# A change to a kernel

A Trainium2 kernel in raw Bass. Each change is traced through the code before it is run; then its result is given, and at the end why.

## The kernel

This version passes the check below.

~~~python
from contextlib import ExitStack
import concourse.bass as bass
from concourse import mybir
P = 128
F32 = mybir.dt.float32
F32R = mybir.dt.float32r
I32 = mybir.dt.int32
ALU = mybir.AluOpType
ACT = mybir.ActivationFunctionType
ONE_HOT = (4, 13, 18, 19, 21, 22, 23, 5, 6, 8)
ROWS = 125
def feature_order(feats):
    return [f for f in range(feats) if f not in ONE_HOT] + list(ONE_HOT)
def chunking(feats):
    half = (feats - 1) // 2
    per_chunk = -(-feats // 3)
    return half, per_chunk
def w1_rows(feats, dense):
    half, per_chunk = chunking(feats)
    order = feature_order(feats)
    pairs = feats * (feats - 1) // 2
    rows = []
    for i in range(feats):
        rows.append(pairs + i if i < dense else -2 if i == dense else -1)
        for k in range(1, half + 1):
            a, b = sorted((order[i], order[(i + k) % feats]))
            rows.append(b * (b - 1) // 2 + a)
    return rows
def dlrm_tower(nc, dense, idx_rows, ids_hot, tables, w1, w2, b2, w3, y):
    T, FEATS = idx_rows.shape[1:]
    D = tables[0].shape[1]
    DENSE = dense.shape[2]
    KR, KC, H1 = w1.shape
    C2 = w3.shape[1]
    H2 = C2 * P
    C1 = H1 // P
    TILE = P
    HALF, PER_CHUNK = chunking(FEATS)
    assert D == P and FEATS == 2 * HALF + 1 and KC * PER_CHUNK == FEATS and KR == PER_CHUNK * (HALF + 1)
    GATHERED = [f for f in range(FEATS) if f not in ONE_HOT]
    GF = len(GATHERED)
    O = len(ONE_HOT)
    QUAD = 4
    QUADS = -(-GF // QUAD)
    EB = 2
    HT = 2
    HALVES = T // HT
    HN = HT * TILE
    TB = 2 * HT
    PITCH = 28
    CH = [tables[f].shape[0] // ROWS for f in ONE_HOT]
    KINDS = sorted(set(CH))
    AT = [sum(CH[:o]) for o in range(O + 1)]
    GROUP = 2
    GROUPS = [c // GROUP for c in CH]
    SLOTS = 6
    LOOK = 1
    IDS = 7
    BANKS = 3
    J = 4
    GROUPS32 = TILE // J
    PER_BANK = GROUPS32 // 2
    WRAP = HALF
    FROWS = FEATS + WRAP
    YB = 2
    assert all(tables[f].shape[0] == ROWS * c and c % GROUP == 0 for f, c in zip(ONE_HOT, CH))
    assert SLOTS >= LOOK * max(GROUPS)
    SPLIT = 112
    RAW = max(CH) * D
    RAWS = HT * TILE * PITCH // RAW
    def quad(q):
        return range(q * QUAD, min(GF, (q + 1) * QUAD))
    def plan(t):
        h, odd = divmod(t, HT)
        last = t == T - 1
        hots = []
        if h + 1 < HALVES:
            first = O * 2 // 5
            hots = [("hot", h + 1, o) for o in (range(first, O) if odd else range(first))]
        parts = 2 if last else 4 if odd else 3
        dots = []
        if t > 0:
            cuts = [GROUPS32 * i // parts for i in range(parts + 1)]
            dots = [("dots", t - 1, a, b) for a, b in zip(cuts, cuts[1:])]
        rest = [(kind, t - 2) for kind in ("flat", "layer1", "layer2", "layer3")] if t > 1 else []
        held = 0 if odd else QUADS - 2
        out = []
        for q in range(QUADS):
            if t > 0:
                out.append(("quad", t, q))
            out += dots[q:q + 1]
            if last and q == 1:
                out += rest[1:]
            elif last and q == 2:
                out += [("ring", t - 1), ("flat", t - 1)]
            elif last and q == 3:
                out += [(kind, t - 1) for kind in ("layer1", "layer2", "layer3")]
            elif not last or q == 0:
                out += rest[q:q + 1]
            if q >= held:
                a, b = q - held, QUADS - held
                out += hots[len(hots) * a // b:len(hots) * (a + 1) // b]
        if t > 0 and not last:
            out.append(("ring", t - 1))
        return out
    HOT0 = [("hot", 0, o) for o in range(O)]
    START = []
    for q in range(QUADS):
        START += HOT0[O * q // QUADS:O * (q + 1) // QUADS] + [("quad", 0, q)]
    END = [("dots", T - 1, 0, GROUPS32), ("ring", T - 1)]
    END += [(kind, T - 1) for kind in ("flat", "layer1", "layer2", "layer3")]
    ORDER = START + [step for t in range(T) for step in plan(t)] + END
    USE = {step: u for u, step in enumerate(step for step in ORDER if step[0] in ("quad", "hot"))}
    TURNED = {step: i + 1 for i, step in enumerate(s for s in USE if s[0] == "quad")}
    HOTS = [step for step in USE if step[0] == "hot"]
    BEFORE = [0]
    for _, _, o in HOTS:
        BEFORE.append(BEFORE[-1] + GROUPS[o])
    READ = {step: n for n, step in enumerate(HOTS)}
    ctx = ExitStack()
    with ctx:
        def sb(name, shape, dt=F32):
            return ctx.enter_context(nc.sbuf_tensor(name, shape, dt))
        def ps(name, shape):
            return ctx.enter_context(nc.psum_tensor(name, shape, F32))
        def sem(name):
            return ctx.enter_context(nc.semaphore(name))
        idx = sb("idx", [P, T, FEATS], I32)
        dense_sb = sb("dense_sb", [P, T, DENSE])
        emb = sb("emb", [P, EB, GF, D])
        tbl = sb("tbl", [P, 2, AT[O], D], F32R)
        ids = sb("ids", [P, IDS, HN], I32)
        one_hot = sb("one_hot", [P, SLOTS, GROUP, HN], F32R)
        row_i = sb("row_i", [P, len(KINDS), max(CH)], I32)
        row_of = sb("row_of", [P, len(KINDS), max(CH)])
        embT = sb("embT", [P, TB, TILE, PITCH])
        flat = sb("flat", [P, FROWS, 32])
        pairs = sb("pairs", [P, 2, FEATS, HALF + 1])
        flatT = sb("flatT", [P, 2, KC, TILE])
        h1T = sb("h1T", [P, C1, TILE])
        h2T = sb("h2T", [P, C2, TILE])
        y_sb = sb("y_sb", [1, 2, YB * TILE])
        w1_sb = sb("w1_sb", [P, KC, H1])
        w2_sb = sb("w2_sb", [P, C1, H2])
        w3_sb = sb("w3_sb", [P, C2])
        b2_sb = sb("b2_sb", [P, C2])
        ident = sb("ident", [P, P])
        embT_feats = embT[:, :, :, :].rearrange("p t c f -> p t f c")
        raw_space = embT[:, HT:TB, :, :].rearrange("p t c f -> p (t c f)")
        def raw(o, a, b):
            return raw_space[a:b, o % RAWS * RAW:o % RAWS * RAW + CH[o] * D]
        embT_ps = [ps(f"embT_ps{i}", [P, 512]) for i in range(BANKS)]
        gram_ps = ps("gram_ps", [P, 2, 512])
        flat_ps = ps("flat_ps", [P, 512])
        h1_ps = ps("h1_ps", [P, 512])
        out_ps = ps("out_ps", [P, 512])
        def by_column(c0, c1):
            view = gram_ps[:, :, 0:PER_BANK * FEATS].rearrange("p b (g c) -> p c b g", c=FEATS)
            return view[:, c0:c1, :, :]
        def ring():
            whole = flat[:, :, :]
            return bass.AP(whole.tensor, whole.offset + 32, [list(whole.ap[0]), [33, FEATS], [32, HALF]])
        ident_zeroed = sem("ident_zeroed")
        ident_ready = sem("ident_ready")
        rows_numbered = sem("rows_numbered")
        rows_ready = sem("rows_ready")
        gram_zeroed = sem("gram_zeroed")
        idx_first = sem("idx_first")
        idx_rest = sem("idx_rest")
        staged = [sem(f"staged{o}") for o in range(O)]
        high_ready = sem("high_ready")
        low_ready = sem("low_ready")
        ids_loaded = [sem(f"ids_loaded{b}") for b in range(IDS)]
        hot_built = sem("hot_built")
        hot_used = sem("hot_used")
        weights_loaded = sem("weights_loaded")
        dense_loaded = sem("dense_loaded")
        gathered = [[sem(f"gathered{b}_{q}") for q in range(QUADS)] for b in range(EB)]
        turned = sem("turned")
        embT_ready = sem("embT_ready")
        dotted = sem("dotted")
        flat_filled = sem("flat_filled")
        dense_placed = sem("dense_placed")
        pairs_ready = sem("pairs_ready")
        flat_turned = sem("flat_turned")
        flatT_ready = sem("flatT_ready")
        h1_summed = sem("h1_summed")
        h1_ready = sem("h1_ready")
        h2_summed = sem("h2_summed")
        h2_ready = sem("h2_ready")
        y_summed = sem("y_summed")
        y_ready = sem("y_ready")
        y_stored = [sem(f"y_stored{b}") for b in range(2)]
        WEIGHTS = 16 * 4
        block = ctx.enter_context(nc.Block())
        def store(sp, b):
            sp.wait_ge(y_ready, YB * (b + 1))
            sp.dma_start(y[b * YB * TILE:(b + 1) * YB * TILE, :].rearrange("n a -> a n"),
                         y_sb[0:1, b % 2, :]).then_inc(y_stored[b % 2], 16)
        @block.sync
        def _(sp):
            def load_ids(n):
                _, h, o = HOTS[n]
                if n >= IDS:
                    sp.wait_ge(hot_built, BEFORE[n - IDS + 1])
                src = ids_hot[o:o + 1, h * HN:(h + 1) * HN].to_broadcast([P, HN])
                sp.dma_start(ids[:, n % IDS, :], src).then_inc(ids_loaded[n % IDS], 16)
            def load_table(o):
                if o >= RAWS:
                    sp.wait_ge(low_ready, o - RAWS + 1)
                rows = tables[ONE_HOT[o]].rearrange("(p c) d -> p (c d)", p=ROWS)
                for a, b in ((0, SPLIT), (SPLIT, ROWS)):
                    sp.dma_start(raw(o, a, b), rows[a:b, :]).then_inc(staged[o], 16)
            sp.dma_start(idx[:, 0, :], idx_rows[:, 0, :]).then_inc(idx_first, 16)
            for o in range(O):
                load_table(o)
                load_ids(o)
                if o == 2:
                    sp.dma_start(idx[:, 1:T, :], idx_rows[:, 1:T, :]).then_inc(idx_rest, 16)
            sp.dma_start(dense_sb[:, :, :], dense).then_inc(dense_loaded, 16)
            sp.dma_start(w1_sb[0:KR, :, :], w1).then_inc(weights_loaded, 16)
            sp.dma_start(w2_sb[:, :, :], w2.rearrange("(k p) n -> p k n", p=P)).then_inc(weights_loaded, 16)
            sp.dma_start(w3_sb[:, :], w3).then_inc(weights_loaded, 16)
            sp.dma_start(b2_sb[:, :], b2).then_inc(weights_loaded, 16)
            stored = 0
            for n in range(O, len(HOTS)):
                if HOTS[n][1] - 1 >= stored + 3:
                    store(sp, stored)
                    stored += 1
                load_ids(n)
            for b in range(stored, T // YB):
                store(sp, b)
            for b in range(2):
                sp.wait_ge(y_stored[b], 16 * (T // YB // 2))
        @block.gpsimd
        def _(pool):
            pool.memset(ident[:, :], 0.0).then_inc(ident_zeroed, 1)
            pool.wait_ge(ident_zeroed, 1)
            pool.affine_select(out=ident[:, :], in_=ident[:, :], compare_op=ALU.not_equal, fill=1.0, base=0,
                               pattern=[[-1, P]], channel_multiplier=1).then_inc(ident_ready, 1)
            for i, c in enumerate(KINDS):
                pool.iota(row_i[:, i, 0:c], pattern=[[1, c]], base=0, channel_multiplier=c).then_inc(rows_numbered, 1)
            for t in range(T):
                if t == 0:
                    pool.wait_ge(idx_first, 16)
                elif t == 1:
                    pool.wait_ge(idx_rest, 16)
                for q in range(QUADS):
                    if t >= EB:
                        pool.wait_ge(turned, TURNED["quad", t - EB, q])
                    for s in quad(q):
                        f = GATHERED[s]
                        pool.indirect_dma_start(
                            emb[:, t % EB, s, :], None, tables[f][:, :],
                            bass.IndirectOffsetOnAxis(ap=idx[:, t, f:f + 1], axis=0),
                        ).then_inc(gathered[t % EB][q], 16)
        @block.tensor
        def _(pe):
            def bank_of(step):
                u = USE[step]
                if u >= BANKS:
                    pe.wait_ge(embT_ready, u - BANKS + 1)
                return embT_ps[u % BANKS]
            def read_table(h, o):
                out = bank_of(("hot", h, o))
                if h == 0:
                    pe.wait_ge(low_ready, o + 1)
                for i in range(GROUPS[o]):
                    k = BEFORE[READ["hot", h, o]] + i
                    pe.wait_ge(hot_built, k + 1)
                    for c in range(GROUP):
                        chunk = i * GROUP + c
                        for part in range(2):
                            mm = pe.matmul(out[:, 0:HN], tbl[0:ROWS, part, AT[o] + chunk, :],
                                           one_hot[0:ROWS, k % SLOTS, c, :],
                                           start=(chunk == 0 and part == 0),
                                           stop=(chunk == CH[o] - 1 and part == 1))
                    mm.then_inc(hot_used, 1)
            def turn(t, q):
                pe.wait_ge(gathered[t % EB][q], 16 * len(quad(q)) * (t // EB + 1))
                out = bank_of(("quad", t, q))
                for i, s in enumerate(quad(q)):
                    mm = pe.transpose(out[:, i * P:(i + 1) * P], emb[:, t % EB, s, :], ident[:, :])
                mm.then_inc(turned, 1)
            def dots(t, first, end):
                if first == 0:
                    uses = [USE["quad", t, QUADS - 1], USE["hot", t // HT, O - 1]]
                    pe.wait_ge(embT_ready, max(uses) + 1)
                    if t == 0:
                        pe.wait_ge(gram_zeroed, 1)
                    else:
                        pe.wait_ge(flat_filled, 2 * t)
                for g in range(first, end):
                    b, at = divmod(g, PER_BANK)
                    for j in range(J):
                        rows = embT[:, t % TB, j * GROUPS32 + g, 0:FEATS]
                        mm = pe.matmul(gram_ps[32 * j:32 * j + FEATS, b, at * FEATS:(at + 1) * FEATS], rows, rows,
                                       start=True, stop=True)
                if end == GROUPS32:
                    mm.then_inc(dotted, 1)
            def turn_flat(t):
                pe.wait_ge(pairs_ready, t + 1)
                pe.wait_ge(dense_placed, t + 1)
                if t > 0:
                    pe.wait_ge(flatT_ready, t)
                rows = pairs[:, t % 2, :, :].rearrange("p i n -> p (i n)")
                for k in range(KC):
                    mm = pe.transpose(flat_ps[0:KR, k * TILE:(k + 1) * TILE], rows[:, k * KR:(k + 1) * KR], ident[:, :])
                mm.then_inc(flat_turned, 1)
            def layer1(t):
                pe.wait_ge(flatT_ready, t + 1)
                if t == 0:
                    pe.wait_ge(weights_loaded, WEIGHTS)
                else:
                    pe.wait_ge(h1_ready, t)
                for c in range(C1):
                    for k in range(KC):
                        mm = pe.matmul(h1_ps[:, c * TILE:(c + 1) * TILE], w1_sb[0:KR, k, c * P:(c + 1) * P],
                                       flatT[0:KR, t % 2, k, :], start=(k == 0), stop=(k == KC - 1))
                mm.then_inc(h1_summed, 1)
            def layer2(t):
                pe.wait_ge(h1_ready, t + 1)
                if t > 0:
                    pe.wait_ge(y_ready, t)
                for c in range(C2):
                    for k in range(C1):
                        mm = pe.matmul(out_ps[:, c * TILE:(c + 1) * TILE], w2_sb[:, k, c * P:(c + 1) * P],
                                       h1T[:, k, :], start=(k == 0), stop=(k == C1 - 1))
                mm.then_inc(h2_summed, 1)
            def layer3(t):
                pe.wait_ge(h2_ready, C2 * (t + 1))
                for k in range(C2):
                    mm = pe.matmul(out_ps[0:1, C2 * TILE:(C2 + 1) * TILE], w3_sb[:, k:k + 1], h2T[:, k, :],
                                   start=(k == 0), stop=(k == C2 - 1))
                mm.then_inc(y_summed, 1)
            pe.wait_ge(ident_ready, 1)
            for kind, *of in ORDER:
                if kind == "quad":
                    turn(*of)
                elif kind == "hot":
                    read_table(*of)
                elif kind == "dots":
                    dots(*of)
                elif kind == "flat":
                    turn_flat(*of)
                elif kind == "layer1":
                    layer1(*of)
                elif kind == "layer2":
                    layer2(*of)
                elif kind == "layer3":
                    layer3(*of)
        @block.vector
        def _(dve):
            def split_low(o):
                dve.wait_ge(high_ready, o + 1)
                dve.tensor_tensor(tbl[0:ROWS, 1, AT[o]:AT[o + 1], :],
                                  raw(o, 0, ROWS).rearrange("p (c d) -> p c d", d=D),
                                  tbl[0:ROWS, 0, AT[o]:AT[o + 1], :].bitcast(F32),
                                  ALU.subtract).then_inc(low_ready, 1)
            def build(n):
                _, _, o = HOTS[n]
                dve.wait_ge(ids_loaded[n % IDS], 16 * (n // IDS + 1))
                for i in range(GROUPS[o]):
                    k = BEFORE[n] + i
                    if k >= SLOTS:
                        dve.wait_ge(hot_used, k - SLOTS + 1)
                    for c in range(GROUP):
                        chunk = i * GROUP + c
                        done = dve.tensor_scalar(one_hot[0:ROWS, k % SLOTS, c, :], ids[0:ROWS, n % IDS, :],
                                                 row_of[0:ROWS, KINDS.index(CH[o]), chunk:chunk + 1], None,
                                                 ALU.is_equal)
                    done.then_inc(hot_built, 1)
            def place_dense(t):
                if t == 0:
                    dve.wait_ge(dense_loaded, 16)
                if t >= 2:
                    dve.wait_ge(flat_turned, t - 1)
                dve.tensor_copy(pairs[:, t % 2, 0:DENSE, 0], dense_sb[:, t, :]).then_inc(dense_placed, 1)
            def fill_flat(t):
                dve.wait_ge(dotted, t + 1)
                if t > 0:
                    dve.wait_ge(pairs_ready, t)
                dve.transpose(flat[:, 0:FEATS, :], by_column(0, FEATS)).then_inc(flat_filled, 1)
                dve.transpose(flat[:, FEATS:FROWS, :], by_column(0, WRAP)).then_inc(flat_filled, 1)
            dve.memset(pairs[:, :, DENSE + 1:FEATS, 0], 0.0)
            dve.memset(pairs[:, :, DENSE:DENSE + 1, 0], 1.0)
            dve.memset(gram_ps[:, :, :], 0.0).then_inc(gram_zeroed, 1)
            dve.wait_ge(rows_numbered, len(KINDS))
            for i, c in enumerate(KINDS):
                dve.tensor_copy(row_of[:, i, 0:c], row_i[:, i, 0:c]).then_inc(rows_ready, 1)
            dve.wait_ge(rows_ready, len(KINDS))
            for o in range(O):
                split_low(o)
                build(o)
            for kind, *of in ORDER:
                if kind == "hot" and READ["hot", of[0], of[1]] + LOOK >= O:
                    n = READ["hot", of[0], of[1]] + LOOK
                    if n < len(HOTS):
                        build(n)
                elif kind == "dots" and of[2] == GROUPS32:
                    fill_flat(of[0])
                    place_dense(of[0])
        @block.scalar
        def _(act):
            def split_high(o):
                act.wait_ge(staged[o], 32)
                act.copy(tbl[0:ROWS, 0, AT[o]:AT[o + 1], :],
                         raw(o, 0, ROWS).rearrange("p (c d) -> p c d", d=D)).then_inc(high_ready, 1)
            def copy_hot(h, o):
                n = READ["hot", h, o]
                if h == 1:
                    act.wait_ge(low_ready, O)
                elif h > 1:
                    act.wait_ge(dotted, HT * (h - 1))
                act.wait_ge(hot_used, BEFORE[n + 1])
                at = h % 2 * HT
                act.copy(embT_feats[:, at:at + HT, GF + o, :],
                         embT_ps[USE["hot", h, o] % BANKS][:, 0:HN].rearrange("p (t c) -> p t c", t=HT),
                         ).then_inc(embT_ready, 1)
            def copy_quad(t, q):
                n = len(quad(q))
                act.wait_ge(turned, TURNED["quad", t, q])
                act.copy(embT_feats[:, t % TB, quad(q)[0]:quad(q)[0] + n, :],
                         embT_ps[USE["quad", t, q] % BANKS][:, 0:n * P].rearrange("p (f c) -> p f c", f=n),
                         ).then_inc(embT_ready, 1)
            def copy_ring(t):
                act.wait_ge(flat_filled, 2 * (t + 1))
                if t >= 2:
                    act.wait_ge(flat_turned, t - 1)
                act.copy(pairs[:, t % 2, :, 1:HALF + 1], ring()).then_inc(pairs_ready, 1)
            def copy_flat(t):
                act.wait_ge(flat_turned, t + 1)
                act.copy(flatT[0:KR, t % 2, :, :],
                         flat_ps[0:KR, 0:KC * TILE].rearrange("p (k c) -> p k c", k=KC)).then_inc(flatT_ready, 1)
            def relu1(t):
                act.wait_ge(h1_summed, t + 1)
                act.activation(h1T[:, :, :], h1_ps[:, 0:C1 * TILE].rearrange("p (k c) -> p k c", k=C1),
                               ACT.Relu).then_inc(h1_ready, 1)
            def relu2(t):
                act.wait_ge(h2_summed, t + 1)
                if t == 0:
                    act.wait_ge(weights_loaded, WEIGHTS)
                for c in range(C2):
                    act.activation(h2T[:, c, :], out_ps[:, c * TILE:(c + 1) * TILE], ACT.Relu,
                                   bias=b2_sb[:, c:c + 1]).then_inc(h2_ready, 1)
            def copy_y(t):
                act.wait_ge(y_summed, t + 1)
                b = t // YB
                if b >= 2:
                    act.wait_ge(y_stored[b % 2], 16 * (b // 2))
                act.copy(y_sb[0:1, b % 2, t % YB * TILE:(t % YB + 1) * TILE],
                         out_ps[0:1, C2 * TILE:(C2 + 1) * TILE]).then_inc(y_ready, 1)
            ahead = 1
            split_high(0)
            for kind, *of in ORDER:
                if kind == "hot" and ahead < O:
                    split_high(ahead)
                    ahead += 1
                if kind == "quad":
                    copy_quad(*of)
                elif kind == "hot":
                    copy_hot(*of)
                elif kind == "ring":
                    copy_ring(*of)
                elif kind == "flat":
                    copy_flat(*of)
                elif kind == "layer1":
                    relu1(*of)
                elif kind == "layer2":
                    relu2(*of)
                elif kind == "layer3":
                    copy_y(*of)
def kernel(**inputs):
    import numpy as np
    import concourse.bacc as bacc
    from concourse.bass_utils import run_bass_kernel_spmd
    arrays = {name: np.ascontiguousarray(a) for name, a in inputs.items()}
    batch, feats = arrays["ids"].shape
    ids, dense = arrays.pop("ids"), arrays.pop("dense_ctx")
    arrays["idx_rows"] = np.ascontiguousarray(ids.reshape(-1, P, feats).transpose(1, 0, 2))
    arrays["ids_hot"] = np.ascontiguousarray(ids.T[list(ONE_HOT)])
    arrays["dense_rows"] = np.ascontiguousarray(dense.reshape(-1, P, dense.shape[1]).transpose(1, 0, 2))
    w1, b1 = arrays.pop("W_top1"), arrays.pop("b_top1")
    rows = np.concatenate([w1, np.zeros_like(b1)[None], b1[None]])
    half, per_chunk = chunking(feats)
    order = [len(w1) if r == -1 else len(w1) + 1 if r == -2 else r for r in w1_rows(feats, dense.shape[1])]
    arrays["W1_ring"] = np.ascontiguousarray(
        rows[order].reshape(-1, per_chunk * (half + 1), w1.shape[1]).transpose(1, 0, 2))
    for name in ("b_top2", "W_top3"):
        arrays[name] = np.ascontiguousarray(arrays[name].reshape(-1, P).T)
    nc = bacc.Bacc("TRN2", target_bir_lowering=False, num_devices=1)
    ap = {name: nc.dram_tensor(f"in_{name}", a.shape, mybir.dt.from_np(a.dtype), kind="ExternalInput").ap()
          for name, a in arrays.items()}
    y = nc.dram_tensor("out_y", (batch, 1), F32, kind="ExternalOutput").ap()
    dlrm_tower(nc, ap["dense_rows"], ap["idx_rows"], ap["ids_hot"], [ap[f"tbl_{f}"] for f in range(feats)],
               ap["W1_ring"], ap["W_top2"], ap["b_top2"], ap["W_top3"], y)
    r = run_bass_kernel_spmd(nc, [{f"in_{name}": a for name, a in arrays.items()}], core_ids=[0])
    return r.results[0]["out_y"]
~~~

## The check

Each version is built for the chip and then run in the instruction-level simulator with its race detector on. The run must end, and the outputs must be finite and agree with the reference within bounds. A version can fail by a data race, a semaphore race, a deadlock, NaN or inf, wrong values, a read of memory that it has not written, or a refusal by the build. The simulator fills memory that was never written with NaN and refuses most reads of bytes that still belong to an earlier tile. The race detector takes semaphore waits and drains, with what follows from them, as order. Queue order serves between TensorE's matmuls and transposes, except in the row-tile case below; on another engine it does not order a compute instruction's write after an earlier compute instruction's read, whatever the distance. It also counts as data races, when nothing orders them, two engines on one PSUM bank and 32-partition quadrant, reads included; two matmuls from different row tiles of one tiling mode into one bank and quadrant; and two Pool instructions in which different Q7 cores both read or both write the same 16 partitions, the cores being counted from each operand's start partition. A wait on an engine's compute instruction covers its earlier compute instructions. Most reads of SBUF or PSUM bytes last written under another tensor's name are refused, padding included.

## Change 1, to the kernel above

~~~diff
--- before.py
+++ after.py
@@ -31,8 +31,7 @@
     D = tables[0].shape[1]
     DENSE = dense.shape[2]
     KR, KC, H1 = w1.shape
-    C2 = w3.shape[1]
-    H2 = C2 * P
+    H2 = w2.shape[1]
     C1 = H1 // P
     TILE = P
     HALF, PER_CHUNK = chunking(FEATS)
@@ -47,7 +46,7 @@
     HALVES = T // HT
     HN = HT * TILE
     TB = 2 * HT
-    PITCH = 28
+    PITCH = FEATS
     CH = [tables[f].shape[0] // ROWS for f in ONE_HOT]
     KINDS = sorted(set(CH))
     AT = [sum(CH[:o]) for o in range(O + 1)]
@@ -55,14 +54,13 @@
     GROUPS = [c // GROUP for c in CH]
     SLOTS = 6
     LOOK = 1
-    IDS = 7
+    IDS = 6
     BANKS = 3
     J = 4
     GROUPS32 = TILE // J
     PER_BANK = GROUPS32 // 2
     WRAP = HALF
     FROWS = FEATS + WRAP
-    YB = 2
     assert all(tables[f].shape[0] == ROWS * c and c % GROUP == 0 for f, c in zip(ONE_HOT, CH))
     assert SLOTS >= LOOK * max(GROUPS)
     SPLIT = 112
@@ -71,45 +69,43 @@
     def quad(q):
         return range(q * QUAD, min(GF, (q + 1) * QUAD))
     def plan(t):
-        h, odd = divmod(t, HT)
-        last = t == T - 1
+        h, odd = divmod(t + 1, HT)
+        odd = 1 - odd
         hots = []
-        if h + 1 < HALVES:
-            first = O * 2 // 5
-            hots = [("hot", h + 1, o) for o in (range(first, O) if odd else range(first))]
-        parts = 2 if last else 4 if odd else 3
-        dots = []
-        if t > 0:
-            cuts = [GROUPS32 * i // parts for i in range(parts + 1)]
-            dots = [("dots", t - 1, a, b) for a, b in zip(cuts, cuts[1:])]
-        rest = [(kind, t - 2) for kind in ("flat", "layer1", "layer2", "layer3")] if t > 1 else []
-        held = 0 if odd else QUADS - 2
+        if t == 0:
+            hots = HOT0
+        elif h < HALVES:
+            hots = [("hot", h, o) for o in (range(O // 2) if odd else range(O // 2, O))]
+        cuts = [GROUPS32 * i // 4 for i in range(5)]
+        dots = [("dots", t - 1, a, b) for a, b in zip(cuts, cuts[1:])] if t > 0 else []
+        after = [[] for _ in range(QUADS)]
+        if t > 1:
+            after[0].append(("flat", t - 2))
+        if t > 2 and odd:
+            after[1].append(("layer1", t - 3))
+            after[2].append(("layer1", t - 2))
+        elif t > 2:
+            after[1].append(("layer2", t - 4))
+            after[2].append(("layer2", t - 3))
+        if t == T - 1:
+            after[3] += [("ring", t - 1), ("layer2", t - 3), ("layer2", t - 2), ("flat", t - 1)]
         out = []
         for q in range(QUADS):
+            mine = hots[len(hots) * q // QUADS:len(hots) * (q + 1) // QUADS]
+            if t == 0:
+                out += mine
+            out.append(("quad", t, q))
+            out += dots[q:q + 1]
+            out += after[q]
             if t > 0:
-                out.append(("quad", t, q))
-            out += dots[q:q + 1]
-            if last and q == 1:
-                out += rest[1:]
-            elif last and q == 2:
-                out += [("ring", t - 1), ("flat", t - 1)]
-            elif last and q == 3:
-                out += [(kind, t - 1) for kind in ("layer1", "layer2", "layer3")]
-            elif not last or q == 0:
-                out += rest[q:q + 1]
-            if q >= held:
-                a, b = q - held, QUADS - held
-                out += hots[len(hots) * a // b:len(hots) * (a + 1) // b]
-        if t > 0 and not last:
+                out += mine
+        if 0 < t < T - 1:
             out.append(("ring", t - 1))
         return out
     HOT0 = [("hot", 0, o) for o in range(O)]
-    START = []
-    for q in range(QUADS):
-        START += HOT0[O * q // QUADS:O * (q + 1) // QUADS] + [("quad", 0, q)]
-    END = [("dots", T - 1, 0, GROUPS32), ("ring", T - 1)]
-    END += [(kind, T - 1) for kind in ("flat", "layer1", "layer2", "layer3")]
-    ORDER = START + [step for t in range(T) for step in plan(t)] + END
+    END = [("dots", T - 1, 0, GROUPS32), ("layer1", T - 2), ("ring", T - 1), ("flat", T - 1), ("layer2", T - 2),
+           ("layer1", T - 1), ("layer2", T - 1)]
+    ORDER = [step for t in range(T) for step in plan(t)] + END
     USE = {step: u for u, step in enumerate(step for step in ORDER if step[0] in ("quad", "hot"))}
     TURNED = {step: i + 1 for i, step in enumerate(s for s in USE if s[0] == "quad")}
     HOTS = [step for step in USE if step[0] == "hot"]
@@ -136,14 +132,15 @@
         embT = sb("embT", [P, TB, TILE, PITCH])
         flat = sb("flat", [P, FROWS, 32])
         pairs = sb("pairs", [P, 2, FEATS, HALF + 1])
-        flatT = sb("flatT", [P, 2, KC, TILE])
-        h1T = sb("h1T", [P, C1, TILE])
-        h2T = sb("h2T", [P, C2, TILE])
-        y_sb = sb("y_sb", [1, 2, YB * TILE])
+        flatT = sb("flatT", [P, KC, HT * TILE])
+        h1T = sb("h1T", [P, C1, HT * TILE])
+        h2 = sb("h2", [P, H2])
+        y_parts = sb("y_parts", [P, H2])
+        y_sb = sb("y_sb", [P, T])
         w1_sb = sb("w1_sb", [P, KC, H1])
         w2_sb = sb("w2_sb", [P, C1, H2])
-        w3_sb = sb("w3_sb", [P, C2])
-        b2_sb = sb("b2_sb", [P, C2])
+        w3_sb = sb("w3_sb", [P, H2])
+        b2_sb = sb("b2_sb", [P, H2])
         ident = sb("ident", [P, P])
         embT_feats = embT[:, :, :, :].rearrange("p t c f -> p t f c")
         raw_space = embT[:, HT:TB, :, :].rearrange("p t c f -> p (t c f)")
@@ -153,7 +150,7 @@
         gram_ps = ps("gram_ps", [P, 2, 512])
         flat_ps = ps("flat_ps", [P, 512])
         h1_ps = ps("h1_ps", [P, 512])
-        out_ps = ps("out_ps", [P, 512])
+        h2_ps = ps("h2_ps", [P, 2, H2])
         def by_column(c0, c1):
             view = gram_ps[:, :, 0:PER_BANK * FEATS].rearrange("p b (g c) -> p c b g", c=FEATS)
             return view[:, c0:c1, :, :]
@@ -168,6 +165,7 @@
         idx_first = sem("idx_first")
         idx_rest = sem("idx_rest")
         staged = [sem(f"staged{o}") for o in range(O)]
+        ids_as_floats = sem("ids_as_floats")
         high_ready = sem("high_ready")
         low_ready = sem("low_ready")
         ids_loaded = [sem(f"ids_loaded{b}") for b in range(IDS)]
@@ -188,15 +186,15 @@
         h1_ready = sem("h1_ready")
         h2_summed = sem("h2_summed")
         h2_ready = sem("h2_ready")
-        y_summed = sem("y_summed")
         y_ready = sem("y_ready")
-        y_stored = [sem(f"y_stored{b}") for b in range(2)]
+        y_stored = sem("y_stored")
         WEIGHTS = 16 * 4
         block = ctx.enter_context(nc.Block())
-        def store(sp, b):
-            sp.wait_ge(y_ready, YB * (b + 1))
-            sp.dma_start(y[b * YB * TILE:(b + 1) * YB * TILE, :].rearrange("n a -> a n"),
-                         y_sb[0:1, b % 2, :]).then_inc(y_stored[b % 2], 16)
+        def halves_of(t):
+            return t if t >= T - HT else t // HT * HT + HT - 1
+        def store(sp, t):
+            sp.wait_ge(y_ready, t + 1)
+            sp.dma_start(y[t * TILE:(t + 1) * TILE, :], y_sb[:, t:t + 1]).then_inc(y_stored, 16)
         @block.sync
         def _(sp):
             def load_ids(n):
@@ -220,18 +218,17 @@
             sp.dma_start(dense_sb[:, :, :], dense).then_inc(dense_loaded, 16)
             sp.dma_start(w1_sb[0:KR, :, :], w1).then_inc(weights_loaded, 16)
             sp.dma_start(w2_sb[:, :, :], w2.rearrange("(k p) n -> p k n", p=P)).then_inc(weights_loaded, 16)
-            sp.dma_start(w3_sb[:, :], w3).then_inc(weights_loaded, 16)
-            sp.dma_start(b2_sb[:, :], b2).then_inc(weights_loaded, 16)
+            sp.dma_start(w3_sb[:, :], w3.to_broadcast([P, H2])).then_inc(weights_loaded, 16)
+            sp.dma_start(b2_sb[:, :], b2.to_broadcast([P, H2])).then_inc(weights_loaded, 16)
             stored = 0
             for n in range(O, len(HOTS)):
-                if HOTS[n][1] - 1 >= stored + 3:
+                while HT * HOTS[n][1] - 1 >= stored + 7:
                     store(sp, stored)
                     stored += 1
                 load_ids(n)
-            for b in range(stored, T // YB):
-                store(sp, b)
-            for b in range(2):
-                sp.wait_ge(y_stored[b], 16 * (T // YB // 2))
+            for t in range(stored, T):
+                store(sp, t)
+            sp.wait_ge(y_stored, 16 * T)
         @block.gpsimd
         def _(pool):
             pool.memset(ident[:, :], 0.0).then_inc(ident_zeroed, 1)
@@ -307,32 +304,30 @@
                 for k in range(KC):
                     mm = pe.transpose(flat_ps[0:KR, k * TILE:(k + 1) * TILE], rows[:, k * KR:(k + 1) * KR], ident[:, :])
                 mm.then_inc(flat_turned, 1)
-            def layer1(t):
-                pe.wait_ge(flatT_ready, t + 1)
-                if t == 0:
+            def layer1(n):
+                alone = n >= T - HT
+                pe.wait_ge(flatT_ready, n + 1 if alone else n // HT * HT + HT)
+                if n == 0:
                     pe.wait_ge(weights_loaded, WEIGHTS)
                 else:
-                    pe.wait_ge(h1_ready, t)
-                for c in range(C1):
+                    pe.wait_ge(h1_ready, n)
+                width = TILE if alone else HT * TILE
+                x = flatT[0:KR, :, n % HT * TILE:(n % HT + 1) * TILE] if alone else flatT[0:KR, :, :]
+                first, count = (0, C1) if alone else (n % HT * C1 // HT, C1 // HT)
+                for i in range(count):
+                    c = first + i
                     for k in range(KC):
-                        mm = pe.matmul(h1_ps[:, c * TILE:(c + 1) * TILE], w1_sb[0:KR, k, c * P:(c + 1) * P],
-                                       flatT[0:KR, t % 2, k, :], start=(k == 0), stop=(k == KC - 1))
+                        mm = pe.matmul(h1_ps[:, i * width:(i + 1) * width], w1_sb[0:KR, k, c * P:(c + 1) * P],
+                                       x[:, k, :], start=(k == 0), stop=(k == KC - 1))
                 mm.then_inc(h1_summed, 1)
             def layer2(t):
-                pe.wait_ge(h1_ready, t + 1)
-                if t > 0:
-                    pe.wait_ge(y_ready, t)
-                for c in range(C2):
-                    for k in range(C1):
-                        mm = pe.matmul(out_ps[:, c * TILE:(c + 1) * TILE], w2_sb[:, k, c * P:(c + 1) * P],
-                                       h1T[:, k, :], start=(k == 0), stop=(k == C1 - 1))
+                pe.wait_ge(h1_ready, halves_of(t) + 1)
+                if t >= 2:
+                    pe.wait_ge(h2_ready, t - 1)
+                for k in range(C1):
+                    mm = pe.matmul(h2_ps[:, t % 2, :], h1T[:, k, t % HT * TILE:(t % HT + 1) * TILE], w2_sb[:, k, :],
+                                   start=(k == 0), stop=(k == C1 - 1))
                 mm.then_inc(h2_summed, 1)
-            def layer3(t):
-                pe.wait_ge(h2_ready, C2 * (t + 1))
-                for k in range(C2):
-                    mm = pe.matmul(out_ps[0:1, C2 * TILE:(C2 + 1) * TILE], w3_sb[:, k:k + 1], h2T[:, k, :],
-                                   start=(k == 0), stop=(k == C2 - 1))
-                mm.then_inc(y_summed, 1)
             pe.wait_ge(ident_ready, 1)
             for kind, *of in ORDER:
                 if kind == "quad":
@@ -347,8 +342,6 @@
                     layer1(*of)
                 elif kind == "layer2":
                     layer2(*of)
-                elif kind == "layer3":
-                    layer3(*of)
         @block.vector
         def _(dve):
             def split_low(o):
@@ -359,14 +352,19 @@
                                   ALU.subtract).then_inc(low_ready, 1)
             def build(n):
                 _, _, o = HOTS[n]
-                dve.wait_ge(ids_loaded[n % IDS], 16 * (n // IDS + 1))
+                of = ids[0:ROWS, n % IDS, :]
+                if n < O:
+                    dve.wait_ge(ids_as_floats, n + 1)
+                    of = of.bitcast(F32)
+                else:
+                    dve.wait_ge(ids_loaded[n % IDS], 16 * (n // IDS + 1))
                 for i in range(GROUPS[o]):
                     k = BEFORE[n] + i
                     if k >= SLOTS:
                         dve.wait_ge(hot_used, k - SLOTS + 1)
                     for c in range(GROUP):
                         chunk = i * GROUP + c
-                        done = dve.tensor_scalar(one_hot[0:ROWS, k % SLOTS, c, :], ids[0:ROWS, n % IDS, :],
+                        done = dve.tensor_scalar(one_hot[0:ROWS, k % SLOTS, c, :], of,
                                                  row_of[0:ROWS, KINDS.index(CH[o]), chunk:chunk + 1], None,
                                                  ALU.is_equal)
                     done.then_inc(hot_built, 1)
@@ -376,6 +374,14 @@
                 if t >= 2:
                     dve.wait_ge(flat_turned, t - 1)
                 dve.tensor_copy(pairs[:, t % 2, 0:DENSE, 0], dense_sb[:, t, :]).then_inc(dense_placed, 1)
+            def layer3(t):
+                dve.wait_ge(h2_summed, t + 1)
+                if t == 0:
+                    dve.wait_ge(weights_loaded, WEIGHTS)
+                dve.tensor_tensor(h2[:, :], h2_ps[:, t % 2, :], b2_sb[:, :], ALU.add).then_inc(h2_ready, 1)
+                dve.wait_ge(h2_ready, t + 1)
+                dve.scalar_tensor_tensor(y_parts[:, :], h2[:, :], 0.0, w3_sb[:, :], ALU.max, ALU.mult,
+                                         accum_out=y_sb[:, t:t + 1]).then_inc(y_ready, 1)
             def fill_flat(t):
                 dve.wait_ge(dotted, t + 1)
                 if t > 0:
@@ -400,12 +406,17 @@
                 elif kind == "dots" and of[2] == GROUPS32:
                     fill_flat(of[0])
                     place_dense(of[0])
+                elif kind == "layer2":
+                    layer3(*of)
         @block.scalar
         def _(act):
             def split_high(o):
                 act.wait_ge(staged[o], 32)
                 act.copy(tbl[0:ROWS, 0, AT[o]:AT[o + 1], :],
                          raw(o, 0, ROWS).rearrange("p (c d) -> p c d", d=D)).then_inc(high_ready, 1)
+            def float_ids(n):
+                act.wait_ge(ids_loaded[n % IDS], 16 * (n // IDS + 1))
+                act.copy(ids[0:ROWS, n % IDS, :].bitcast(F32), ids[0:ROWS, n % IDS, :]).then_inc(ids_as_floats, 1)
             def copy_hot(h, o):
                 n = READ["hot", h, o]
                 if h == 1:
@@ -430,31 +441,25 @@
                 act.copy(pairs[:, t % 2, :, 1:HALF + 1], ring()).then_inc(pairs_ready, 1)
             def copy_flat(t):
                 act.wait_ge(flat_turned, t + 1)
-                act.copy(flatT[0:KR, t % 2, :, :],
+                act.copy(flatT[0:KR, :, t % HT * TILE:(t % HT + 1) * TILE],
                          flat_ps[0:KR, 0:KC * TILE].rearrange("p (k c) -> p k c", k=KC)).then_inc(flatT_ready, 1)
-            def relu1(t):
-                act.wait_ge(h1_summed, t + 1)
-                act.activation(h1T[:, :, :], h1_ps[:, 0:C1 * TILE].rearrange("p (k c) -> p k c", k=C1),
-                               ACT.Relu).then_inc(h1_ready, 1)
-            def relu2(t):
-                act.wait_ge(h2_summed, t + 1)
-                if t == 0:
-                    act.wait_ge(weights_loaded, WEIGHTS)
-                for c in range(C2):
-                    act.activation(h2T[:, c, :], out_ps[:, c * TILE:(c + 1) * TILE], ACT.Relu,
-                                   bias=b2_sb[:, c:c + 1]).then_inc(h2_ready, 1)
-            def copy_y(t):
-                act.wait_ge(y_summed, t + 1)
-                b = t // YB
-                if b >= 2:
-                    act.wait_ge(y_stored[b % 2], 16 * (b // 2))
-                act.copy(y_sb[0:1, b % 2, t % YB * TILE:(t % YB + 1) * TILE],
-                         out_ps[0:1, C2 * TILE:(C2 + 1) * TILE]).then_inc(y_ready, 1)
+            def relu1(n):
+                act.wait_ge(h1_summed, n + 1)
+                if n >= T - HT:
+                    act.activation(h1T[:, :, n % HT * TILE:(n % HT + 1) * TILE],
+                                   h1_ps[:, :].rearrange("p (k c) -> p k c", k=C1), ACT.Relu).then_inc(h1_ready, 1)
+                else:
+                    first = n % HT * C1 // HT
+                    act.activation(h1T[:, first:first + C1 // HT, :],
+                                   h1_ps[:, :].rearrange("p (k c) -> p k c", k=C1 // HT),
+                                   ACT.Relu).then_inc(h1_ready, 1)
             ahead = 1
             split_high(0)
+            float_ids(0)
             for kind, *of in ORDER:
                 if kind == "hot" and ahead < O:
                     split_high(ahead)
+                    float_ids(ahead)
                     ahead += 1
                 if kind == "quad":
                     copy_quad(*of)
@@ -466,10 +471,6 @@
                     copy_flat(*of)
                 elif kind == "layer1":
                     relu1(*of)
-                elif kind == "layer2":
-                    relu2(*of)
-                elif kind == "layer3":
-                    copy_y(*of)
 def kernel(**inputs):
     import numpy as np
     import concourse.bacc as bacc
@@ -487,7 +488,7 @@
     arrays["W1_ring"] = np.ascontiguousarray(
         rows[order].reshape(-1, per_chunk * (half + 1), w1.shape[1]).transpose(1, 0, 2))
     for name in ("b_top2", "W_top3"):
-        arrays[name] = np.ascontiguousarray(arrays[name].reshape(-1, P).T)
+        arrays[name] = arrays[name].reshape(1, -1)
     nc = bacc.Bacc("TRN2", target_bir_lowering=False, num_devices=1)
     ap = {name: nc.dram_tensor(f"in_{name}", a.shape, mybir.dt.from_np(a.dtype), kind="ExternalInput").ap()
           for name, a in arrays.items()}
~~~

### Trace

1. Hunks in diff order.
 - `H2 = w2.shape[1]`, C2 gone. `PITCH = FEATS` alters `embT` and `raw_space`. `IDS` goes 7 to 6; `YB` goes.
 - `plan`, `END`, `ORDER`: tile 0 enters `plan`; layer1 and layer2 move to alternate tiles; layer3 is no longer a step.
 - Buffers: `flatT` and `h1T` hold two tiles; `h2`, `y_parts` and a wide `y_sb` are new; `w3_sb` and `b2_sb` become [P, H2].
 - PSUM: `out_ps` becomes `h2_ps` [P, 2, H2].
 - Semaphores: `ids_as_floats` new, `y_summed` gone, `y_stored` single.
 - SP: per-tile stores, broadcast loads of w3 and b2.
 - PE: paired layer1; layer2 with h1T stationary; layer3 removed.
 - DVE: `build` reads float ids for n < O; `layer3` added.
 - ACT: `float_ids` added, `relu1` rewritten, `relu2` and `copy_y` removed.
 - Host: b2 and w3 shaped (1, H2).

2. Sizes. FEATS is odd and a multiple of 3, it must exceed 23, and 28 was its pitch: 27. So HALF=13, KC=3, KR=126, GF=17, QUADS=5, O=10. The old `out_ps` used C2*128+128 columns of 512, so H2 is at most 384. Old banks: 3 embT, 2 gram, flat, h1, out, which is 8. With H2=384, `h2_ps` would take 3072 bytes and a ninth bank. With H2=256 it takes 2*256*4 = 2048 bytes, exactly one bank, and with H2=128 half of one. In every case that fits, both slots of `h2_ps` lie in one bank. H2=256 is taken below.

3. Space. `embT` loses 4*128*4 = 2 KiB, `ids` 1 KiB, the old y_sb 2 KiB, h2T about 1 KiB. `h1T`, `h2`, `y_parts`, `w3_sb` and `b2_sb` add roughly 6 KiB. `flatT` keeps its size. Growth is small and T is not printed, so no sum is formed.

4. Does `PITCH` 27 break raw staging? `RAWS = HT * TILE * PITCH // RAW` is recomputed as 6912 // (max(CH)*128). max(GROUPS) is at most 6, so RAW is at most 1536 and RAWS at least 4. `load_table` waits `low_ready` at o-RAWS+1, so slot reuse follows the subtract.

5. ids. For n=6, slot 0, `load_ids` waits `hot_built` at BEFORE[1], which is build(0) finished. build(0) itself waited `ids_as_floats` 1, so the ACT in-place copy is done too. Can ACT stall in a cycle? At hot step 5 it runs `float_ids(6)`, which needs build(0), long past. At hot step 0 it needs table 1 and ids 1, from SP without dependence on PE. No cycle. Float ids against the float `row_of` compare equal for such small integers. For n ≥ O ids stay int32 as before.

6. Schedule. With `odd = 1 - odd`, odd equals t % 2. t=1 gives hots of half 1, 0..4; t=2 gives half 1, 5..9; t=3 gives half 2, 0..4. Each tile t ≥ 1 has one hot per q. t=3 has layer1(0), layer1(1); t=4 has layer2(0) after q=1 and layer2(1) after q=2; t=5 has layer1(2), layer1(3).

7. flatT and h1T reuse. copy_flat(2) at t=4 waits `flat_turned` 3; turn_flat(2) follows layer1(1) on PE, whose matmuls complete in program order. relu1(2) at t=5 waits `h1_summed` 3, and layer1(2) follows layer2(1). layer1(1) waits `h1_ready` 1 before rewriting `h1_ps`. layer2(0) waits `halves_of(0) + 1` = 2. All closed by those waits.

8. Now `h2_ps`. The wait is `if t >= 2: pe.wait_ge(h2_ready, t - 1)`. At layer2(1) there is no wait on DVE at all; at layer2(2) the value is 1, which is layer3(0)'s add. So layer2(t) awaits the read of t-2 in its own slot, but not the read of t-1 in the other slot. Is layer3(t-1)'s read, `dve.tensor_tensor(h2[:, :], h2_ps[:, t % 2, :], ...)`, ordered with layer2(t)'s write by another chain?
 Take t=4. PE between layer2(0) and layer2(1): the hot of q=1, quad(4,2), a dots part, layer2(1). The hot of q=1 needs `hot_built`, but DVE builds it at the hot of q=0 (LOOK=1), before layer3(0). The hot of q=2, built after layer3(0), comes after layer2(1) on PE. quad(4,2) waits `embT_ready` from ACT, whose steps wait on PE there, and `gathered` from Pool, which waits `turned`. The dots part has first ≠ 0, so no `flat_filled` wait. Nothing carries layer3(0) to PE.

9. So layer2(1) writes columns 256..511 of the bank on all four quadrants while layer3(0) may be reading columns 0..255. The Trainium skill's PSUM page says engines collide by bank and quadrant whatever the columns, and that guarding must go by bank. The check counts that as a data race. At t=T-1, `("layer2", t - 3), ("layer2", t - 2)` stand back to back: the only wait on DVE between is PE's for `h2_ready` T-4, met by layer3(T-5), while layer3(T-4) reads just as layer2(T-3) begins.

10. `h2` on DVE: scalar_tensor_tensor of tile t reads `h2`; the tensor_tensor of tile t+1 writes it. That later write waits `h2_summed` t+2, from a PE instruction that step 8 shows need not follow DVE's read. `y_ready` is awaited only by SP. For tile 1, the intervening build waits `hot_used` for earlier PE work. Under the check, DVE queue order does not order a write after an earlier read, so this is a second unordered pair. The read of `h2` after its own add is closed by `dve.wait_ge(h2_ready, t + 1)`.

11. Remaining. `b2_sb` and `w3_sb` have 32 of the 64 counts in `WEIGHTS`, awaited by DVE at t=0. The DVE add takes one PSUM input and one SBUF input, which is legal. Matmul width is 256 in one bank. Stores wait `y_ready` t+1, and the last waits 16*T. `y_sb` columns are distinct per tile. No cycle appears, since layer2's waits all point to earlier steps.

12. Weighing. The build appears to fit 8 banks. The PSUM bank pair at layer2(1) against layer3(0) is unordered by any semaphore on every schedule, and the `h2` overwrite is unordered besides. Both are data races, and they are met before any final value is compared. The forecast is a data race.

Verdict before the run: it fails with a data race (chance of passing: 5 in 100).

### Result

The version failed with a data race.

~~~text
PsumBankConflict: PSUM bank conflict (core 0): PE WRITE(h2_ps) and the earlier DVE READ(h2_ps) both use PSUM bank 7, partitions 0-31, and nothing orders them: the earlier instruction is DVE instruction #253 and engine PE is only synchronized with DVE instructions through #252.
Prior Instruction I-6229 : DVE TensorTensor wait:S[weights_loaded]>=64 out=[dt.float32@h2_set:[[256, 128], [1, 256]]] in=[dt.float32@h2_ps_set:[[512, 128], [1, 256]], dt.float32@b2_sb_set:[[256, 128], [1, 256]]] op=AluOpType.add  update:S[h2_ready]++1
Current Instruction I-2428 :  PE Matmult wait:S[h1_ready]>=2 out=[dt.float32@h2_ps_set+256:[[512, 128], [1, 256]]] in=[dt.float32@w2_sb_set:[[1024, 128], [1, 256]], dt.float32@h1T_set+128:[[1024, 128], [1, 128]]] start_tensor_calc=True stop_tensor_calc=False tile_size=(128, 128) tile_position=(0, 0) 
~~~

## Trying a fix

Steps 8 and 9 found it: DVE #253 is layer3(0)'s add on columns 0..255, the PE write at `h2_ps_set+256` is layer2(1), both in bank 7. PE must await h2_ready t. Step 10's `h2` overwrite likewise needs a wait for y_ready.

~~~diff
--- before.py
+++ after.py
@@ -323,6 +323,6 @@
             def layer2(t):
                 pe.wait_ge(h1_ready, halves_of(t) + 1)
-                if t >= 2:
-                    pe.wait_ge(h2_ready, t - 1)
+                if t > 0:
+                    pe.wait_ge(h2_ready, t)
                 for k in range(C1):
                     mm = pe.matmul(h2_ps[:, t % 2, :], h1T[:, k, t % HT * TILE:(t % HT + 1) * TILE], w2_sb[:, k, :],
@@ -379,4 +379,6 @@
                 if t == 0:
                     dve.wait_ge(weights_loaded, WEIGHTS)
+                if t > 0:
+                    dve.wait_ge(y_ready, t)
                 dve.tensor_tensor(h2[:, :], h2_ps[:, t % 2, :], b2_sb[:, :], ALU.add).then_inc(h2_ready, 1)
                 dve.wait_ge(h2_ready, t + 1)
~~~

Each layer2 now follows the preceding add out of the shared bank, and each add follows the previous reader of `h2`. The new waits point only to earlier steps of `ORDER`, so no cycle should arise; no memory is added. The y_ready wait also orders the writes of `y_parts`. The remaining risk is a fault the first message hid, such as the accumulator output or the narrower `embT` pitch. Chance of passing: 86 in 100.

The patched version passed the check.

The run confirms that the patched version passes the check; it was not run on a chip. The bank wait cures the reported fault and gives up the overlap of `layer2(t)` with the add of tile t-1, so the second slot of `h2_ps` no longer buys that overlap. The `y_ready` wait closes step 10's pair, and orders some pairs already ordered by other waits. No run tested that hunk alone, so its need rests on step 10's reading of the code, not on a run.

## Why change 1 failed

The rule is the check's, and the Trainium skill's PSUM page states it too: two engines on one bank and 32-partition quadrant need an order, whatever the columns. Two slots in one bank therefore share one guard. In the passing kernel `pe.wait_ge(y_ready, t)` in `layer2` protected `out_ps`.

A chip can be harmed: the PSUM page reports `PSUM_COLLISION` and wrong data for such overlaps at disjoint columns. Whether these two instructions overlap in time is not run.

The trace in hindsight. Steps 8 and 9 decided it, and they hold. Step 6 is false at "Each tile t ≥ 1 has one hot per q": at t=T-1, `divmod(t + 1, HT)` gives h=HALVES, so `hots` is empty. The pair at t=4 is untouched by this.

The result settles step 2's assumed H2=256: the message shows an `h2_ps` row of 512 and width 256. Step 10's second fault, the overwrite of `h2`, was not reported. The patched version does not have it, since `dve.wait_ge(y_ready, t)` precedes the add from tile 1 on. Step 2's FEATS=27 was inferred, not printed.

To carry over. When a PSUM buffer gains two slots inside one 2 KiB bank, check that every two accesses by different engines to the same bank and 32-partition quadrant are ordered, reads included, whichever slot each one touches.
